# A change to a kernel

A Trainium2 kernel in raw Bass. Each change is traced through the code before it is run; then its result is given, and at the end why.

## The inputs

From the reference program:

~~~python
kernel_name = 'mk_gnn_preln_d1_gnn_r32_e59da9'
_drawn_inputs = setup_inputs
def setup_inputs(seed: int=0):
    np.random.seed(seed)
    _w = jnp.asarray
    def _rec_inputs():
        import jax
        import jax.numpy as jnp
        _gk = jax.random.key(seed)
        x = -0.0003713 + 1 * jax.random.normal(jax.random.fold_in(_gk, 1), (50000, 128), jnp.float32)
        src = jax.random.randint(jax.random.fold_in(_gk, 2), (25000,), 0, 50000, jnp.int32)
        dst = jax.random.randint(jax.random.fold_in(_gk, 3), (25000,), 0, 50000, jnp.int32)
        _o = jnp.argsort(dst, stable=True)
        src = src[_o]
        dst = dst[_o]
        edge_type_64 = jax.random.randint(jax.random.fold_in(_gk, 12), (25000,), 0, 64, jnp.int32)
        return (x, src, dst, edge_type_64)
    x, src, dst, edge_type_64 = _rec_inputs()
    def _L0_gnn_setup():
        import jax, jax.numpy as jnp
        import numpy as np
        N_HOPS = 3
        N_ENTITIES = 3125
        EMB = 128
        N_EDGES = 18750
        N_REL = 64
        key = jax.random.key(seed)
        k1, k2, k3, k4, k5, k6 = jax.random.split(key, 6)
        entity_emb = jax.random.normal(k1, (N_ENTITIES, EMB), dtype=jnp.float32)
        edge_emb = jax.random.normal(k2, (N_REL, EMB), dtype=jnp.float32)
        q_w = jax.random.normal(k3, (EMB, EMB), dtype=jnp.float32) * (1.0 / np.sqrt(EMB))
        k_w = jax.random.normal(k4, (EMB, EMB), dtype=jnp.float32) * (1.0 / np.sqrt(EMB))
        edge_index = jax.random.randint(k5, (2, N_EDGES), 0, N_ENTITIES, dtype=jnp.int64)
        edge_type = jax.random.randint(k6, (N_EDGES,), 0, N_REL, dtype=jnp.int64)
        return {'entity_emb': entity_emb, 'edge_emb': edge_emb, 'q_w': q_w, 'k_w': k_w, 'edge_index': edge_index, 'edge_type': edge_type, 'mess_dropout': 0}
    _L0_gnn_all = _L0_gnn_setup()
    _L0_gnn_in = {k: v for k, v in _L0_gnn_all.items() if k in ('edge_emb', 'q_w', 'k_w')}
    del _L0_gnn_all
    return {'x': x, 'src': src, 'dst': dst, 'edge_type_64': edge_type_64, 'L0_gnn_edge_emb': _L0_gnn_in['edge_emb'], 'L0_gnn_q_w': _L0_gnn_in['q_w'], 'L0_gnn_k_w': _L0_gnn_in['k_w']}
def setup_inputs(seed=0):
    import zlib
    import numpy as np
    out = dict(_drawn_inputs(seed))
    spreads = {}
    factors = {}
    for name, (base, spread) in spreads.items():
        noise = np.random.default_rng([zlib.crc32(name.encode()), seed]).standard_normal(out[name].shape)
        drawn = base * np.exp(spread * noise) if base else spread * noise
        out[name] = jnp.asarray(drawn.astype(out[name].dtype))
    for name, factor in factors.items():
        out[name] = (out[name] * factor).astype(out[name].dtype)
    return out
~~~

## The kernel

This version passes the check below. Parts that the changes do not touch are left out, as marked.

~~~python
from contextlib import ExitStack
import concourse.bass as bass
from concourse import mybir
F32 = mybir.dt.float32
I32 = mybir.dt.int32
U8 = mybir.dt.uint8
BF16 = mybir.dt.bfloat16
ALU = mybir.AluOpType
ACT = mybir.ActivationFunctionType
# ... lines 10 to 15 stand in the diff
Q = NT // 2
GT = 4
NG = NT // GT
NP = NG // 2
TS = 5
RS = 4
GH = NG // 2
NB = 5
LAG = NB + 1
DE = 16
NDE = 13
XE = 3
EROWS = P * DE
SC = 256
# ... lines 30 to 37 stand in the diff
EPS = 1e-5
PADKEY = 65536.0
NOSEG = 200.0
NTYPES_PAD = 64.0
LN_SUM, LN_DIF, LN_Q, LN_A, LN_Y, LN_RS, LN_NB = range(7)
# ... lines 43 to 50 left out
CARRY_AT = [SOFT_AT[h] + (h > 0) + -(-Q // PARTS[h]) + 1 for h in range(HOPS)]
# ... lines 52 to 54 left out
def sums_at(h, s):
    n = s - CARRY_AT[h]
    if n < 0 or s >= STEPS[h] - 1:
# ... lines 58 to 63 stand in the diff
def sums_before(h):
    return range(sums_first(h), min(sums_first(h) + 5, GH))
def sums_left(h):
    return range(sums_before(h).stop, GH)
def parts_left(h, j):
    left = sums_left(h)
    each = -(-Q // len(left))
    n = j - left.start
    return range(n * each, min((n + 1) * each, Q))
def gnn_kernel(nc, x, src, dst, etype, edge_emb, q_w, k_w, out):
    ctx = ExitStack()
    with ctx:
        def sb(name, shape, dt=F32):
            return ctx.enter_context(nc.sbuf_tensor(name, shape, dt))
        def sem(name):
            return ctx.enter_context(nc.semaphore(name))
        def dram(name, shape, dt=F32):
# ... lines 81 to 96 stand in the diff
        thT = sb("thT", [P, 2 * GT, D])
        wr = sb("wr", [P, 2 * GT, D])
        ohT = sb("ohT", [P, 2, GT * P])
        typ = sb("typ", [P, 2, GT * P], U8)
        junk = sb("junk", [P, GT, D], BF16)
        sqj = sb("sqj", [P, GT, D], BF16)
        ident = sb("ident", [P, P])
# ... lines 104 to 109 left out
        stats = sb("stats", [P, 4 * GT + DE, 6])
        lns = [sb(f"lns{u}", [P, 7, 4 * GT + DE]) for u in range(2)]
        dstats = stats[:, 0:DC, :]
        dlns = lns[0][:, :, 0:DC]
        minus1 = sb("minus1", [1, 1])
        onesr = sb("onesr", [1, P])
        gf = sb("gf", [Q, 2, R], BF16)
# ... lines 117 to 124 stand in the diff
        G_, WGF, WGB, GN, GNEG, WGFN, WGBN, GNNEG = range(8)
        lcol = sb("lcol", [P, NT])
        hidx = sb("hidx", [P, NT], I32)
        tidx = sb("tidx", [P, NT], I32)
        lidx = sb("lidx", [P, NT], I32)
        mfl = sb("mfl", [P, 2, NT], BF16)
        invc = sb("invc", [P, NT])
# ... lines 132 to 134 left out
        wcol = sb("wcol", [P, NT])
        wfl = sb("wfl", [P, Q, 2])
        bcg = sb("bcg", [P, 3, NT], BF16)
        ssq = sb("ssq", [P, 2, NB * GT])
        nwt = sb("nwt", [P, 4, NB * GT])
        nsc = sb("nsc", [P, NB * GT])
# ... lines 141 to 146 left out
        fxr = sb("fxr", [Q, 2, D])
# ... lines 148 to 155 left out
        flat = rt[:, :, :].rearrange("p n f -> p (n f)")
# ... lines 157 to 173 left out
        LH, LT, LS, LL, LF, LB, LSP = range(7)
        lx = [early(4 + k, P) for k in range(7)]
# ... lines 176 to 184 stand in the diff
        one_in = [hr[:, (2 + w) * GT:(3 + w) * GT, :] for w in range(2)]
        two_in = [hd[:, w * GT:(w + 1) * GT, :] for w in range(2)]
        ps = [ctx.enter_context(nc.psum_tensor(f"ps{i}", [P, GT, D], F32)) for i in range(8)]
        def bank(k):
            return ps[k][:, :, :].rearrange("p n f -> p (n f)")
        B_TR, B_KW, B_Z, B_REL, B_T, B_S = 0, 1, 2, 4, 5, 7
        S_LIN, S_ROW, S_CAR, S_W, S_FIX, S_COL = 0, 128, 328, 332, 200, 456
        def row(k):
            return bank(B_S)[0:1, S_ROW + k * Q:S_ROW + (k + 1) * Q]
        def col(k, n=P):
            return bank(B_S)[0:n, S_COL + k:S_COL + k + 1]
        s_ld = sem("s_ld")
        s_cl = sem("s_cl")
        s_const = sem("s_const")
        s_zero = sem("s_zero")
        s_z = sem("s_z")
        s_qT = sem("s_qT")
        s_qTs = sem("s_qTs")
        s_dve = sem("s_dve")
        s_srt = sem("s_srt")
        s_xp = sem("s_xp")
        s_go = sem("s_go")
        s_idx = sem("s_idx")
        s_wr = sem("s_wr")
        s_rd = sem("s_rd")
        s_bc = sem("s_bc")
        s_seg = sem("s_seg")
        s_segp = sem("s_segp")
# ... lines 213 to 217 left out
        s_cy = [sem(f"s_cy{b}") for b in range(2)]
        s_t = [sem(f"s_t{r}") for r in range(TS)]
# ... lines 220 to 225 left out
        s_rs = [sem(f"s_rs{r}") for r in range(RS)]
        s_rl = [sem(f"s_rl{r}") for r in range(RS)]
        s_ac = sem("s_ac")
        s_as = [sem(f"s_as{r}") for r in range(TS)]
        s_lc = [sem(f"s_lc{r}") for r in range(TS)]
        s_rt = sem("s_rt")
# ... lines 232 to 239 left out
        s_sq = sem("s_sq")
        s_nr = sem("s_nr")
        s_ag = sem("s_ag")
        s_cs = sem("s_cs")
        s_fl = [sem(f"s_fl{r}") for r in range(2)]
        s_sc = [sem(f"s_sc{r}") for r in range(RS)]
        s_xd = [sem(f"s_xd{u}") for u in range(2)]
        s_od = [sem(f"s_od{u}") for u in range(2)]
# ... lines 248 to 253 stand in the diff
        s_de = sem("s_de")
        s_pace = sem("s_pace")
        block = ctx.enter_context(nc.Block())
# ... lines 257 to 263 stand in the diff
            return g // n + 1
        def slot_total(r, n):
            return len(range(r, NG, n))
        def t_value(h, g):
            r = g % TS
            if h == 0:
                return 2 * GT * 16 * uses(g, TS)
            return (2 + h - 1) * GT * 16 * slot_total(r, TS) + GT * 16 * uses(g, TS)
        dense_at = {}
# ... lines 273 to 282 stand in the diff
            return a[r0:r0 + DROWS, :].rearrange("(p j) f -> p j f", p=P)
        def early_rows(a, c):
            return a[c * EROWS:(c + 1) * EROWS, :].rearrange("(p j) f -> p j f", p=P)
        @block.sync
        def _(sp):
            sp.wait_ge(s_zero, 1)
            for t, a in zip(raws, (src, dst, etype)):
                sp.dma_start(t[0:Q, 0:2 * R], a[0:E].rearrange("(p c) -> p c", c=2 * R)).then_inc(s_ld, 16)
# ... lines 291 to 293 left out
            sp.wait_ge(s_go, 1)
            sp.dma_start(hs_d[0:1].rearrange("(a b) -> a b", a=1), minus1[:, :]).then_inc(s_wr, 16)
            sp.dma_start(hs_d[1:32769].rearrange("(p c) -> p c", c=SC), kbuf[0]).then_inc(s_wr, 16)
            sp.dma_start(vs_d.rearrange("(p c) -> p c", c=SC), vbuf).then_inc(s_wr, 16)
            sp.wait_ge(s_wr, 48)
            hs_v = bass.AP(tensor=hs_d.tensor, offset=0, ap=[[R, Q], [R * Q, 2], [1, R + 2]])
# ... lines 300 to 308 stand in the diff
                    sp.wait_ge(s_oh, g - 1)
                sp.dma_start(typ[0:NREL, g % 2, :],
                             typ_d[g * GT * P:(g + 1) * GT * P].rearrange("(a b) -> a b", a=1).broadcast_to([NREL, GT * P])
# ... lines 312 to 314 left out
            def load_early(c):
                if c < NDE:
                    if c >= XE:
                        sp.wait_ge(s_oe[c % XE], 16 * (c // XE))
                    sp.dma_start(xe[c % XE], early_rows(x, c)).then_inc(s_xe[c % XE], 16)
# ... lines 320 to 328 stand in the diff
                if c >= 2:
                    sp.wait_ge(s_od[c % 2], 16 * (c // 2))
                sp.dma_start(xd[c % 2], dense_rows(x, c)).then_inc(s_xd[c % 2], 16)
            def store_out(c):
                sp.wait_ge(s_do, c + 1)
                if c == ND - 1:
                    sp.wait_ge(s_od[(c - 1) % 2], 16 * ((c - 1) // 2 + 1))
                sp.dma_start(dense_rows(out, c), xd[c % 2]).then_inc(s_od[c % 2], 16)
            def dense(what, h, s, back):
                if (what, h, s - back) in dense_at:
                    store_out(dense_at[what, h, s - back])
                if (what, h, s) in dense_at:
                    load_x(dense_at[what, h, s] + 1)
# ... lines 342 to 357 stand in the diff
                        load_last(j - LAG + 2)
                else:
                    if j >= LAG:
                        store_agg(h, j - LAG)
                    dense("sums", h, j, 1)
            for h in range(HOPS):
                if h > 0:
                    sp.wait_ge(s_cs, 16 * NG * h)
                    def load_rel(g):
                        if g < NG:
                            if g >= RS:
                                sp.wait_ge(s_rt, h * NG + g - RS + 1)
                            sp.dma_start(flat2(ring(relr, g, RS)), rel_d[g]).then_inc(s_rl[g % RS], 16)
                    def load_agg(g):
# ... lines 372 to 378 stand in the diff
                    load_rel(2)
                    load_rel(3)
                for s in range(STEPS[h]):
                    if h == 0:
                        load_early(s + 1)
                        if s + 1 < NU:
                            for g in UNITS[s + 1]:
                                load_types(g)
# ... lines 387 to 393 stand in the diff
                            for g in UNITS[s]:
                                sp.wait_ge(s_rele, g + 1)
                                sp.dma_start(rel_d[g], flat2(ring(relr, g, RS))).then_inc(s_rs[g % RS], 16)
                    else:
                        load_agg(s + 2)
                        load_rel(s + 4)
                        dense("edges", h, s, 2)
# ... lines 401 to 406 left out
                if h == 0:
                    for r in range(RS):
                        sp.wait_ge(s_rs[r], 16 * slot_total(r, RS))
                    for r in range(TS):
                        sp.wait_ge(s_as[r], 16 * slot_total(r, TS))
# ... lines 412 to 416 left out
                for j in range(GH, NG):
                    sums(h, j)
                if h < HOPS - 1:
                    for g in range(NG - LAG, NG):
                        store_agg(h, g)
                else:
# ... lines 423 to 429 stand in the diff
                sp.wait_ge(s_oe[u], 16 * len(range(u, NDE, XE)))
        @block.gpsimd
        def _(pool):
            G = nc.gpsimd
            def pool_wait(sem_, value):
                pool.wait_ge(sem_, value)
                pool.sem_inc(s_pace, 1)
            G.memset(ident[:, :], 1.0).then_inc(s_const, 1)
            G.iota(pcol[:, :], pattern=[[0, 1]], base=0, channel_multiplier=1,
                   allow_small_or_imprecise_dtypes=True).then_inc(s_const, 1)
            pool.wait_ge(s_const, 2)
            G.affine_select(ident[:, :], ident[:, :], pattern=[[1, P]], base=0, channel_multiplier=-1,
                            compare_op=ALU.is_equal, fill=0.0).then_inc(s_const, 1)
            for k in range(1, 8):
# ... lines 444 to 487 stand in the diff
            class Chain:
                at = 0
                def note(self, ins):
                    self.at = self.at + 1
                    ins.then_inc(s_dve, 1)
                def join(self):
                    dve.wait_ge(s_dve, self.at)
                def __call__(self, ins):
                    self.note(ins)
                    self.join()
            ch = Chain()
            ch.note(V.memset(raws[0], int(PADKEY)))
            ch.note(V.memset(raws[1], 0))
            ch(V.memset(raws[2], 0))
# ... lines 502 to 509 stand in the diff
                    ch.note(ins)
                    done = ch.at
                    if between:
                        between.pop(0)()
                    dve.wait_ge(s_dve, done)
# ... lines 515 to 540 left out
            def dense_out(c):
                dve.wait_ge(s_dh, c + 1)
                V.scalar_tensor_tensor(flat2(xd[c % 2]), flat2(hd), 3.0, flat2(xd[c % 2]), ALU.mult, ALU.add).then_inc(s_do, 1)
# ... lines 544 to 583 left out
            for k in range(1, LOGN + 1):
                apply_sign(kbuf[at], k - 1)
                apply_sign(kbuf[at], k)
                if k > 8:
                    dve.sem_inc(s_srt, 1)
# ... lines 589 to 596 left out
                    dve.sem_inc(s_srt, 1)
# ... lines 598 to 605 left out
            dve.sem_inc(s_go, 1)
            segs = [0]
            def to_pe():
                dve.sem_inc(s_seg, 1)
                segs[0] += 1
                dve.wait_ge(s_segp, segs[0])
# ... lines 612 to 626 left out
            dve.sem_inc(s_idx, 1)
            ch(V.tensor_scalar(vi, vi, NREL - 1, None, ALU.bitwise_and))
            ch(V.tensor_copy(ty8[:, :, 0:R], vi))
            dve.sem_inc(s_go, 1)
# ... lines 631 to 636 left out
            ch.note(V.tensor_scalar(seg0, gf[:, :, :], -1.0, 1.0, ALU.mult, ALU.add))
            ch(V.memset(seg0f, 1.0))
# ... lines 639 to 649 stand in the diff
            ch.note(V.memset(gf[:, :, 0:1], 0.0))
            ch(V.memset(gb[:, :, R - 1:R], 0.0))
            ch.note(V.tensor_scalar(gfn[:, :, :], gf[:, :, :], BIG, -BIG, ALU.mult, ALU.add))
            ch(V.tensor_scalar(gbn[:, :, :], gb[:, :, :], BIG, -BIG, ALU.mult, ALU.add))
            to_pe()
            flags = bank(4)[0:1, :]
            ch.note(V.tensor_copy(keyc[:, :], col(0, Q)))
# ... lines 657 to 712 left out
            def softmax(h, b):
                dve.wait_ge(s_att, h * NG + (b + 1) * GH)
# ... lines 715 to 740 left out
                V.tensor_tensor(wfl[:, :, 1], wcol[:, half], mfl[:, 1, half], ALU.mult).then_inc(s_wf, 1)
            def carries(h, b):
# ... lines 743 to 757 left out
                if b == 0 and h > 0:
                    dve.wait_ge(s_cy[1], 32 * h)
                if b == 1:
                    dve.wait_ge(s_cy[0], 32 * (h + 1))
                V.tensor_copy(fxr[:, :, :].rearrange("p k f -> p (k f)"), bank(B_S)[0:Q, S_FIX:S_FIX + 2 * D]).then_inc(s_fix, 1)
            def weights(h, j):
                if h == 0 and j == 0:
                    dve.wait_ge(s_bc, 16)
                if j >= 2:
# ... lines 767 to 800 stand in the diff
                    if (j - LAG) % NB == 0:
                        norms(h, (j - LAG) // NB)
                    scale(h, j - LAG)
                dense("sums", h, j, 1)
            def early_out(c):
                dve.wait_ge(s_he, c + 1)
                V.scalar_tensor_tensor(flat2(xe[c % XE]), flat2(he), 3.0, flat2(xe[c % XE]), ALU.mult, ALU.add).then_inc(s_de, 1)
# ... lines 808 to 812 left out
            def product(h, g):
                if h == 0:
                    if g == GH:
                        for u in range(XE):
                            dve.wait_ge(s_oe[u], 16 * len(range(u, NDE, XE)))
                    dve.wait_ge(s_rele, g + 1)
# ... lines 819 to 828 stand in the diff
                def score(t):
                    if t == 0:
# ... lines 831 to 833 left out
                        if h > 0:
                            dve.wait_ge(s_lc[g % TS], 16 * ((h - 1) * slot_total(g % TS, TS) + uses(g, TS)))
                    z = bank(B_Z + 2 * (g % 2) + t // 2)[:, (t % 2) * 2 * D:(t % 2) * 2 * D + D] if wide else ps[B_Z + g % 2][:, t, :]
# ... lines 837 to 843 stand in the diff
                return [lambda t=t: score(t) for t in range(GT)]
            for h in range(HOPS):
                for s in range(STEPS[h]):
                    if h == 0:
                        unit = UNITS[s] if s < NU else []
                        old = UNITS[s - 1] if 0 < s <= NU else []
                        older = UNITS[s - 2] if s > 1 else []
                        for i, g in enumerate(unit):
# ... lines 852 to 859 stand in the diff
                                ch.note(V.bn_stats(stats[:, 4 * GT + t, :], xe[s % XE][:, t, :]))
                        ch.join()
# ... lines 862 to 896 left out
                for j in range(NG - NB, NG):
                    scale(h, j)
                if h < HOPS - 1:
                    dve.wait_ge(s_ag, h * NG + GH + 1)
                    to_pe()
                    ch(V.tensor_copy(ucol[:, :], col(1)))
                    to_pe()
                    ch(V.tensor_copy(qwT[:, D:D + 1], col(2)))
        @block.scalar
# ... lines 906 to 912 stand in the diff
            A.copy(qwT[:, 0:D], ps[7][:, 0, :]).then_inc(s_qTs, 1)
            def relu_rows(ln, n0, src_, dst_, n):
                for t in range(n):
                    ins = A.activation(dst_[:, t, :], src_[:, t, :], ACT.Relu, bias=ln[:, LN_NB, n0 + t:n0 + t + 1],
                                       scale=ln[:, LN_RS, n0 + t:n0 + t + 1])
                return ins
            def turned(h, g):
# ... lines 920 to 922 left out
                A.copy(rtT[:, (g % 2) * GT:(g % 2 + 1) * GT, :], ps[B_TR][:, :, :]).then_inc(s_rtTs, 1)
            def tanh(h, g):
# ... lines 925 to 927 left out
                A.activation(thT[:, (g % 2) * GT:(g % 2 + 1) * GT, :], ps[B_KW][:, :, :], ACT.Tanh).then_inc(s_th, 1)
            def related(g):
                act.wait_ge(s_rel, g + 1)
                if g >= RS:
                    act.wait_ge(s_rs[g % RS], 16 * (g // RS))
                    act.wait_ge(s_rt, g - RS + 1)
                A.copy(ring(relr, g, RS), ps[B_REL][:, :, :]).then_inc(s_rele, 1)
# ... lines 935 to 942 left out
            def exps(h, b):
# ... lines 944 to 946 left out
                A.activation(seg_x[:, :], seg_x[:, :], ACT.Exp).then_inc(s_expd, 1)
            def sums(h, j):
                n0 = h * NG + j
                act.wait_ge(s_T, n0 + 1)
                if j >= 2 * NB and j % NB == 0:
                    act.wait_ge(s_ag, n0 - 2 * NB + 1)
                if n0 > 0:
                    act.wait_ge(s_sq, GT * n0)
# ... lines 955 to 965 stand in the diff
                        unit = UNITS[s] if s < NU else []
                        old = UNITS[s - 1] if 0 < s <= NU else []
# ... lines 968 to 974 left out
                        if unit:
# ... lines 976 to 978 left out
                            for i, g in enumerate(unit):
                                relu_rows(lns[s % 2], i * GT, ring(tr, g, TS), ring(tr, g, TS), GT)
                                ins = relu_rows(lns[s % 2], (2 + i) * GT, ring(xr, g, TS), ring(hr, g, RS), GT)
                            ins.then_inc(s_lh, 1)
                        if s < NDE:
                            if s > 0:
                                act.wait_ge(s_de, s)
                            relu_rows(lns[s % 2], 4 * GT, xe[s % XE], he, DE).then_inc(s_he, 1)
# ... lines 987 to 1002 left out
        def _(pe):
            T = nc.tensor
            pe.wait_ge(s_const, 3)
            pe.wait_ge(s_cl, 48)
            T.transpose(ps[7][:, 0, :], qw[:, :], ident[:, :]).then_inc(s_qT, 1)
            for i in range(NPH):
                for way, (kk, vv) in enumerate(((kbuf[0], vbuf), (kT[0], vT))):
                    pe.wait_ge(s_srt, 2 * i + way + 1)
                    for c in range(2):
                        T.transpose(ps[0][:, c, :], kk[:, c * P:(c + 1) * P], ident[:, :])
                        ins = T.transpose(ps[1][:, c, :], vv[:, c * P:(c + 1) * P], ident[:, :])
                    ins.then_inc(s_xp, 1)
# ... lines 1015 to 1018 left out
            def to_tiles(lin_, out_):
                for b in range(2):
                    ins = T.transpose(out_[:, b * Q:(b + 1) * Q], lin_[:, b, :], ident[0:Q, 0:Q])
# ... lines 1022 to 1025 left out
            to_tiles(lx[LH], bank(0)[:, 0:NT]).then_inc(s_segp, 1)
            asked()
            T.matmul(col(0, Q), onesr[:, 0:Q], hp[0:1, 1, 1:2], start=True, stop=True)
            for k in range(2):
                for b in range(2):
                    ins = T.transpose(bank(4)[0:1, k * NT + b * Q:k * NT + (b + 1) * Q], gcol[:, k, b:b + 1], ident[0:Q, 0:Q])
            ins.then_inc(s_segp, 1)
# ... lines 1033 to 1039 left out
            T.matmul(bank(6)[:, 0:NT], onesr[:, :], erow[:, G_, :], start=True, stop=True).then_inc(s_segp, 1)
            def whole_segments():
                asked()
                T.transpose(row(0), seg_f[:, R - 1:R], ident[0:Q, 0:Q])
                T.transpose(row(1), seg_b[:, 0:1], ident[0:Q, 0:Q]).then_inc(s_segp, 1)
                asked()
                for k in range(2):
                    ins = T.transpose(bank(B_S)[0:Q, S_CAR + k:S_CAR + k + 1], rcar[k][:, :], ident[0:1, 0:1])
                ins.then_inc(s_segp, 1)
            def to_columns():
                asked()
                T.transpose(bank(B_S)[:, S_W:S_W + Q], wlin[:, :], ident[0:Q, 0:Q]).then_inc(s_segp, 1)
            for b in range(2):
                whole_segments()
                to_columns()
            def turn(h, g):
                pe.wait_ge(s_rt, h * NG + g + 1)
# ... lines 1057 to 1063 stand in the diff
                if h * NG + g > 0:
                    pe.wait_ge(s_th, h * NG + g)
                T.matmul(bank(B_KW), kw[:, :], flat2(rtT[:, (g % 2) * GT:(g % 2 + 1) * GT, :]), start=True, stop=True).then_inc(s_rg, 1)
            def back(h, g):
                wide = h > 0 and g < GH
                pe.wait_ge(s_th, h * NG + g + 1)
                if g >= 2:
                    pe.wait_ge(s_att, h * NG + g - (0 if g == GH else 1))
                for t in range(GT):
                    th = thT[:, (g % 2) * GT + t, :]
                    if wide:
                        z = bank(B_Z + 2 * (g % 2) + t // 2)[:, (t % 2) * 2 * D:(t % 2) * 2 * D + D + 1]
                        ins = T.matmul(z, th, qwT[:, :], start=True, stop=True)
                    else:
                        ins = T.matmul(ps[B_Z + g % 2][:, t, :], th, qwT[:, 0:D], start=True, stop=True)
                ins.then_inc(s_zz, 1)
            def relations(g):
# ... lines 1081 to 1083 left out
                for t in range(GT):
                    ins = T.matmul(ps[B_REL][:, t, :], ohT[0:NREL, g % 2, t * P:(t + 1) * P], emb[:, :], start=True, stop=True)
                ins.then_inc(s_rel, 1)
            def softmax(b):
                asked()
                T.transpose(bank(B_S)[0:Q, S_LIN:S_LIN + P], att[:, b * Q:(b + 1) * Q], ident[:, :]).then_inc(s_segp, 1)
# ... lines 1090 to 1092 left out
            def parts(h, b, some):
                if not len(some):
                    return
                if some[0] == 0:
                    pe.wait_ge(s_wf, 2 * h + b + 1)
# ... lines 1098 to 1104 stand in the diff
                asked()
                for k in range(2):
                    ins = T.transpose(bank(B_S)[0:Q, S_FIX + k * D:S_FIX + (k + 1) * D], cT[:, k, :], ident[:, :])
                ins.then_inc(s_segp, 1)
            def sums(h, j):
                if j % GH == 0:
                    pe.wait_ge(s_cy[j // GH], 32 * (h + 1))
                pe.wait_ge(s_w, h * NG + j + 1)
# ... lines 1113 to 1119 stand in the diff
                    for j in sums_at(h, s - 1):
                        sums(h, j)
# ... lines 1122 to 1147 left out
                for j in sums_left(h):
                    parts(h, 1, parts_left(h, j))
                    sums(h, j)
                carries()
                for j in range(GH, NG):
# ... lines 1153 to 1159 stand in the diff
def kernel(**inputs):
    import numpy as _np
# ... lines 1162 to 1174 left out
~~~

## The check

Each version is built for the chip and then run in the instruction-level simulator with its race detector on. The run must end, and the outputs must be finite and agree with the reference within bounds. A version can fail by a data race, a semaphore race, a deadlock, NaN or inf, wrong values, a read of memory that it has not written, or a refusal by the build. The simulator fills memory that was never written with NaN and refuses most reads of bytes that still belong to an earlier tile.

## Change 1, to the kernel above

~~~diff
--- before.py
+++ after.py
@@ -10,6 +10,7 @@
 N, E, D, NREL = 50000, 25000, 128, 64
 HOPS = 3
 R = 125
+DP = 129
 NT = E // R
 P = 128
 NS = NT * P
@@ -30,8 +31,8 @@
 LOGN = 15
 DC = 8
 DROWS = P * DC
-ZC = 1000
-NZ = N * D // (P * ZC)
+ZP, ZC = 80, 5375
+NZ = N * DP // (ZP * ZC)
 ND = -(-(N - NDE * EROWS) // DROWS)
 BIG = 2.0e38
 LOWEST = -1.0e38
@@ -58,6 +59,8 @@
         return range(0)
     if h == 0:
         return range(min(2 * n, GH), min(2 * n + 2, GH))
+    if h == 1:
+        return range(min(n, GH), min(n + 1, GH))
     return range(n // 2, n // 2 + 1) if n % 2 == 1 else range(0)
 def sums_first(h):
     return sum(len(sums_at(h, s)) for s in range(STEPS[h]))
@@ -81,16 +84,16 @@
             return nc.dram_tensor(name, shape, dt, kind="Internal").ap()
         hs_d = dram("hs_d", [32768 + 128])
         vs_d = dram("vs_d", [32768])
-        lid_d = dram("lid_d", [NS], U8)
+        lid_d = dram("lid_d", [E], U8)
         typ_d = dram("typ_d", [NS], U8)
-        ntab_d = dram("ntab_d", [N, D])
+        ntab_d = dram("ntab_d", [N, DP])
         rel_d = dram("rel_d", [NG, P, GT * D])
-        acc_d = dram("acc_d", [NG, P, GT * D])
-        agg_d = [dram(f"agg{k}_d", [NG, P, GT * D]) for k in range(HOPS - 1)]
-        rt = sb("rt", [P, NT, D])
-        segbc = sb("segbc", [P, NT, P], U8)
-        tr = sb("tr", [P, TS * GT, D])
-        xr = sb("xr", [P, TS * GT, D])
+        acc_d = dram("acc_d", [NG, P, GT * DP])
+        agg_d = [dram(f"agg{k}_d", [GT + NS, DP]) for k in range(HOPS - 1)]
+        rt = sb("rt", [P, NT, DP])
+        segbc = sb("segbc", [P, NT, R], U8)
+        tr = sb("tr", [P, TS * GT, DP])
+        xr = sb("xr", [P, TS * GT, DP])
         relr = sb("relr", [P, RS * GT, D])
         hr = sb("hr", [P, RS * GT, D])
         rtT = sb("rtT", [P, 2 * GT, D])
@@ -117,8 +120,6 @@
         gb = sb("gb", [Q, 2, R], BF16)
         gfn = sb("gfn", [Q, 2, R], BF16)
         gbn = sb("gbn", [Q, 2, R], BF16)
-        lid8 = sb("lid8", [Q, 2, P], U8)
-        ty8 = sb("ty8", [Q, 2, P], U8)
         gcol = sb("gcol", [Q, 2, 2])
         keyc = sb("keyc", [Q, 1])
         rows = sb("rows", [1, 8, NT], BF16)
@@ -176,9 +177,12 @@
         seg0, seg0f, seg0n = (early(11 + k, R) for k in range(3))
         erow = flat[0:1, 40 * SC:40 * SC + 5 * NT].rearrange("p (k n) -> p k n", k=5)
         whrow = erow[:, 4, :]
-        xe = [rt[:, Q + w * DE:Q + (w + 1) * DE, :] for w in range(XE)]
-        he = rt[:, Q + XE * DE:Q + (XE + 1) * DE, :]
-        zeros = thT[:, :, :].rearrange("p n f -> p (n f)")[:, 0:ZC]
+        lid8 = flat[0:Q, 47 * SC:47 * SC + 64].bitcast(U8)[:, 0:2 * R].rearrange("p (b r) -> p b r", b=2)
+        ty8 = flat[0:Q, 48 * SC:48 * SC + 64].bitcast(U8).rearrange("p (b r) -> p b r", b=2)
+        upper = flat[:, Q * DP:NT * DP]
+        xe = [upper[:, w * DE * D:(w + 1) * DE * D].rearrange("p (n f) -> p n f", f=D) for w in range(XE)]
+        he = upper[:, XE * DE * D:(XE + 1) * DE * D].rearrange("p (n f) -> p n f", f=D)
+        zeros = upper[0:ZP, 0:ZC]
         xd = [hr[:, w * DC:(w + 1) * DC, :] for w in range(2)]
         hd = ohT[:, :, :].rearrange("p u (t f) -> p (u t) f", f=D)
         base_in = [hr[:, w * GT:(w + 1) * GT, :] for w in range(2)]
@@ -248,6 +252,7 @@
         s_dln = sem("s_dln")
         s_dh = sem("s_dh")
         s_do = sem("s_do")
+        s_num = sem("s_num")
         s_xe = [sem(f"s_xe{u}") for u in range(XE)]
         s_oe = [sem(f"s_oe{u}") for u in range(XE)]
         s_he = sem("s_he")
@@ -257,7 +262,13 @@
         def tiles(g):
             return slice(g * GT, (g + 1) * GT)
         def ring(buf, g, n):
-            return buf[:, (g % n) * GT:(g % n + 1) * GT, :]
+            return buf[:, (g % n) * GT:(g % n + 1) * GT, 0:D]
+        def ring_rows(buf, g, n):
+            return flat2(buf[:, (g % n) * GT:(g % n + 1) * GT, :])
+        def edge_rows(g):
+            return rt[:, g * GT:(g + 1) * GT, 0:D]
+        def slot_rows(table, g):
+            return table[GT + g * GT * P:GT + (g + 1) * GT * P, :].rearrange("(p i) f -> p (i f)", p=P)
         def flat2(ap):
             return ap.rearrange("p n f -> p (n f)")
         def uses(g, n):
@@ -273,10 +284,9 @@
         chunks = iter(range(ND))
         for k in range(8):
             dense_at["sums", 0, GH + 3 * k] = next(chunks)
-        for k in range(7):
-            dense_at["edges", 1, 3 * k] = next(chunks)
-        for k in range(8):
-            dense_at["sums", 1, GH + 3 * k] = next(chunks)
+        for h, n in ((1, 7), (2, 8)):
+            for k in range(n):
+                dense_at["edges", h, 3 * k] = next(chunks)
         assert next(chunks, None) is None
         def dense_rows(a, c):
             r0 = min(NDE * EROWS + c * DROWS, N - DROWS)
@@ -300,9 +310,9 @@
             sp.dma_start(hp, hs_v).then_inc(s_rd, 16)
             sp.dma_start(vl, vs_d[0:E].rearrange("(b q r) -> q b r", b=2, r=R)).then_inc(s_rd, 16)
             sp.wait_ge(s_go, 2)
-            sp.dma_start(typ_d.rearrange("(b q r) -> q b r", b=2, r=P), ty8[:, :, :]).then_inc(s_wr, 16)
+            sp.dma_start(typ_d.rearrange("(b q r) -> q b r", b=2, r=P), ty8).then_inc(s_wr, 16)
             sp.wait_ge(s_go, 3)
-            sp.dma_start(lid_d.rearrange("(b q r) -> q b r", b=2, r=P), lid8[:, :, :]).then_inc(s_wr, 16)
+            sp.dma_start(lid_d.rearrange("(b q r) -> q b r", b=2, r=R), lid8).then_inc(s_wr, 16)
             sp.wait_ge(s_wr, 80)
             def load_types(g):
                 if g >= 2:
@@ -320,9 +330,10 @@
             def store_early(c):
                 sp.wait_ge(s_de, c + 1)
                 sp.dma_start(early_rows(out, c), xe[c % XE]).then_inc(s_oe[c % XE], 16)
+            sp.wait_ge(s_z, 16 * (NZ + 1))
             load_early(0)
             sp.dma_start(segbc[:, :, :].rearrange("p n f -> p (n f)"),
-                         lid_d[:].rearrange("(a b) -> a b", a=1).broadcast_to([P, NS])).then_inc(s_bc, 16)
+                         lid_d[:].rearrange("(a b) -> a b", a=1).broadcast_to([P, E])).then_inc(s_bc, 16)
             def load_x(c):
                 if c >= ND:
                     return
@@ -342,16 +353,18 @@
             def carries(h, b):
                 sp.wait_ge(s_fix, 2 * h + b + 1)
                 for k in range(2):
-                    sp.dma_start(rt[R + k:R + k + 1, b * Q:(b + 1) * Q, :], fxr[:, k, :]).then_inc(s_cy[b], 16)
+                    sp.dma_start(rt[R + k:R + k + 1, b * Q:(b + 1) * Q, 0:D], fxr[:, k, :]).then_inc(s_cy[b], 16)
             def load_last(g):
                 if g >= 2:
                     sp.wait_ge(s_ag, (HOPS - 1) * NG + g - 1)
-                sp.dma_start(flat2(base_in[g % 2]), acc_d[g]).then_inc(s_fl[g % 2], 16)
-                sp.dma_start(flat2(one_in[g % 2]), agg_d[0][g]).then_inc(s_fl[g % 2], 16)
-                sp.dma_start(flat2(two_in[g % 2]), agg_d[1][g]).then_inc(s_fl[g % 2], 16)
+                def rows_of(a):
+                    return a.rearrange("p (i f) -> p i f", f=DP)[:, :, 0:D]
+                sp.dma_start(base_in[g % 2], rows_of(acc_d[g])).then_inc(s_fl[g % 2], 16)
+                sp.dma_start(one_in[g % 2], rows_of(slot_rows(agg_d[0], g))).then_inc(s_fl[g % 2], 16)
+                sp.dma_start(two_in[g % 2], rows_of(slot_rows(agg_d[1], g))).then_inc(s_fl[g % 2], 16)
             def store_agg(h, g):
                 sp.wait_ge(s_ag, h * NG + g + 1)
-                sp.dma_start(agg_d[h][g], flat2(rt[:, tiles(g), :])).then_inc(s_cs, 16)
+                sp.dma_start(slot_rows(agg_d[h], g), flat2(rt[:, tiles(g), :])).then_inc(s_cs, 16)
             def sums(h, j):
                 if h == HOPS - 1:
                     if j >= LAG - 2:
@@ -372,7 +385,7 @@
                         if g < NG:
                             if g >= TS:
                                 sp.wait_ge(s_att, h * NG + g - TS + 1)
-                            sp.dma_start(flat2(ring(xr, g, TS)), agg_d[h - 1][g]).then_inc(s_lc[g % TS], 16)
+                            sp.dma_start(ring_rows(xr, g, TS), slot_rows(agg_d[h - 1], g)).then_inc(s_lc[g % TS], 16)
                     for g in range(2):
                         load_rel(g)
                         load_agg(g)
@@ -387,7 +400,7 @@
                         if 0 < s <= NU:
                             for g in UNITS[s - 1]:
                                 sp.wait_ge(s_ac, g + 1)
-                                sp.dma_start(acc_d[g], flat2(ring(xr, g, TS))).then_inc(s_as[g % TS], 16)
+                                sp.dma_start(acc_d[g], ring_rows(xr, g, TS)).then_inc(s_as[g % TS], 16)
                         if 0 < s <= NDE:
                             store_early(s - 1)
                         if s < NU:
@@ -423,7 +436,7 @@
                     for g in range(NG - LAG + 2, NG):
                         load_last(g)
             for r in range(RS):
-                sp.wait_ge(s_sc[r], HOPS * 16 * GT * slot_total(r, RS))
+                sp.wait_ge(s_sc[r], 2 * 16 * GT * slot_total(r, RS))
             for u in range(2):
                 sp.wait_ge(s_od[u], 16 * len(range(u, ND, 2)))
             for u in range(XE):
@@ -444,44 +457,58 @@
                 G.iota(sgn[k], pattern=[[0, SC >> (k + 1)], [-2, 2], [0, 1 << k]], base=1, channel_multiplier=0,
                        allow_small_or_imprecise_dtypes=True).then_inc(s_const, 1)
             G.iota(pbits[:, 8:9], pattern=[[0, 1]], base=0, channel_multiplier=1).then_inc(s_const, 1)
-            def fetch(buf, g, t, table, idx, done):
-                G.indirect_dma_start(out=buf[:, (g % TS) * GT + t, :], out_offset=None, in_=table[:, :],
-                                     in_offset=bass.IndirectOffsetOnAxis(ap=idx[:, g * GT + t:g * GT + t + 1], axis=0)
-                                     ).then_inc(done, 16)
+            G.memset(zeros, 0.0).then_inc(s_zero, 1)
+            def fetch(row, n, table, idx, done):
+                G.indirect_dma_start(out=row, out_offset=None, in_=table[:, :],
+                                     in_offset=bass.IndirectOffsetOnAxis(ap=idx[:, n:n + 1], axis=0)).then_inc(done, 16)
+            def number(b):
+                G.iota(rt[:, b * Q:(b + 1) * Q, D:D + 1].rearrange("p (g i) f -> p g (i f)", i=GT), pattern=[[GT * P, GH], [1, GT]],
+                       base=GT + b * GH * GT * P, channel_multiplier=GT, allow_small_or_imprecise_dtypes=True).then_inc(s_num, 1)
+            def scatter(h, g, table, width):
+                pool_wait(s_ag, h * NG + g + 1)
+                for t in range(GT):
+                    n = g * GT + t
+                    G.indirect_dma_start(out=table[:, :], out_offset=bass.IndirectOffsetOnAxis(ap=lidx[:, n:n + 1], axis=0),
+                                         in_=rt[:, n, 0:width], in_offset=None, bounds_check=N - 1,
+                                         oob_is_err=False).then_inc(s_sc[g % RS], 16)
             pool_wait(s_idx, 1)
             for g in range(NG):
                 if g >= TS:
                     pool_wait(s_rt, g - TS + 1)
                     pool_wait(s_as[g % TS], 16 * (g // TS))
                 for t in range(GT):
-                    fetch(tr, g, t, x, tidx, s_t[g % TS])
-                    fetch(xr, g, t, x, hidx, s_t[g % TS])
-            pool_wait(s_z, 16 * NZ)
-            for h in range(HOPS):
-                c0 = h * NG
-                if h > 0:
-                    for r in range(RS):
-                        pool_wait(s_sc[r], 16 * GT * slot_total(r, RS) * h)
-                    for g in range(NG):
-                        if g >= TS:
-                            pool_wait(s_rt, c0 + g - TS + 1)
-                        for t in range(GT):
-                            fetch(tr, g, t, ntab_d, tidx, s_t[g % TS])
-                    if h < HOPS - 1:
-                        for g in range(NG - TS, NG):
-                            pool_wait(s_t[g % TS], t_value(h, g))
-                if h == HOPS - 1:
-                    for u in range(2):
-                        pool_wait(s_od[u], 16 * len(range(u, ND, 2)))
-                    for u in range(XE):
-                        pool_wait(s_oe[u], 16 * len(range(u, NDE, XE)))
-                for g in range(NG):
-                    pool_wait(s_ag, c0 + g + 1)
-                    for t in range(GT):
-                        G.indirect_dma_start(out=(out if h == HOPS - 1 else ntab_d)[:, :],
-                                             out_offset=bass.IndirectOffsetOnAxis(ap=lidx[:, g * GT + t:g * GT + t + 1], axis=0),
-                                             in_=rt[:, g * GT + t, :], in_offset=None, bounds_check=N - 1,
-                                             oob_is_err=False).then_inc(s_sc[g % RS], 16)
+                    k = (g % TS) * GT + t
+                    fetch(tr[:, k, 0:D], g * GT + t, x, tidx, s_t[g % TS])
+                    fetch(xr[:, k, 0:D], g * GT + t, x, hidx, s_t[g % TS])
+                if g == GH + TS:
+                    number(0)
+            pool_wait(s_z, 16 * (NZ + 1))
+            pool_wait(s_num, 1)
+            for g in range(NG):
+                if g == GH:
+                    pool_wait(s_rt, NG)
+                    number(1)
+                    pool_wait(s_num, 2)
+                scatter(0, g, ntab_d, DP)
+            for r in range(RS):
+                pool_wait(s_sc[r], 16 * GT * slot_total(r, RS))
+            for g in range(NG):
+                if g >= TS:
+                    pool_wait(s_rt, NG + g - TS + 1)
+                for t in range(GT):
+                    fetch(tr[:, (g % TS) * GT + t, :], g * GT + t, ntab_d, tidx, s_t[g % TS])
+            pool_wait(s_cs, 2 * 16 * NG)
+            for g in range(NG):
+                if g >= TS:
+                    pool_wait(s_rt, 2 * NG + g - TS + 1)
+                for t in range(GT):
+                    fetch(tr[:, (g % TS) * GT + t, :], g * GT + t, agg_d[1], tidx, s_t[g % TS])
+            for u in range(2):
+                pool_wait(s_od[u], 16 * len(range(u, ND, 2)))
+            for u in range(XE):
+                pool_wait(s_oe[u], 16 * len(range(u, NDE, XE)))
+            for g in range(NG):
+                scatter(2, g, out, D)
         @block.vector
         def _(dve):
             V = nc.vector
@@ -502,8 +529,8 @@
             dve.sem_inc(s_zero, 1)
             ch.note(V.memset(minus1[:, :], -1.0))
             ch.note(V.memset(onesr[:, :], 1.0))
-            ch(V.memset(zeros, 0.0))
-            dve.sem_inc(s_zero, 1)
+            ch.note(V.memset(xr[:, :, D:D + 1], 0.0))
+            ch.join()
             def layer_norm(st, ln, n, s_out, between=()):
                 between = list(between)
                 def step(ins):
@@ -639,11 +666,11 @@
             ch.note(V.memset(seg0[:, :, 0:1], 0.0))
             ch(V.memset(seg0f[:, :, 0:1], 0.0))
             ch(V.tensor_tensor_scan(seg0n.rearrange(fl2), seg0f.rearrange(fl2), seg0.rearrange(fl2), 0.0, ALU.mult, ALU.add))
+            V.tensor_copy(lid8, seg0n).then_inc(s_go, 1)
             ch.note(V.tensor_copy(lx[LS][:, :, 0:R], seg0n))
             ch.note(V.memset(lx[LS][:, :, R:R + 1], 0.0))
             ch.note(V.tensor_copy(lx[LS][:, :, R + 1:R + 2], seg0n[:, :, R - 1:R]))
             ch(V.memset(lx[LS][:, :, R + 2:P], NOSEG))
-            V.tensor_copy(lid8[:, :, :], lx[LS]).then_inc(s_go, 1)
             ch.note(V.scalar_tensor_tensor(lx[LL][:, :, 0:R], gb[:, :, :], PADKEY, cur, ALU.mult, ALU.add))
             ch.note(V.tensor_tensor(lx[LF][:, :, 0:R], cur, first.to_broadcast([Q, 2, R]), ALU.is_equal))
             ch(V.tensor_tensor(lx[LB][:, :, 0:R], cur, last_.to_broadcast([Q, 2, R]), ALU.is_equal))
@@ -767,34 +794,34 @@
                     dve.wait_ge(s_T, h * NG + j - 1)
                 for t in range(GT):
                     n = j * GT + t
-                    ins = V.tensor_scalar(wr[:, (j % 2) * GT + t, :], segbc[:, n, :], lcol[:, n:n + 1], wcol[:, n:n + 1],
+                    ins = V.tensor_scalar(wr[:, (j % 2) * GT + t, 0:R], segbc[:, n, :], lcol[:, n:n + 1], wcol[:, n:n + 1],
                                           ALU.is_equal, ALU.mult)
                 ins.then_inc(s_w, 1)
             def norms(h, i):
                 dve.wait_ge(s_nr, h * NG + NB * (i + 1))
-                v, y, a, z = (nwt[:, k, :] for k in range(4))
-                ch(V.tensor_scalar(v, ssq[:, i % 2, :], 1e-30, None, ALU.max))
+                v, y, a, z = (nwt[0:R, k, :] for k in range(4))
+                ch(V.tensor_scalar(v, ssq[0:R, i % 2, :], 1e-30, None, ALU.max))
                 ch(V.tensor_scalar(y.bitcast(I32), v.bitcast(I32), -0.5, RSQRT_BITS, ALU.mult, ALU.add))
                 for k in range(3):
                     ch(V.scalar_tensor_tensor(a, y, -0.5, y, ALU.mult, ALU.mult))
                     ch(V.tensor_tensor(a, a, v, ALU.mult))
                     ch(V.scalar_tensor_tensor(z, a, 1.5, y, ALU.add, ALU.mult))
                     y, z = z, y
-                ch(V.scalar_tensor_tensor(nsc[:, :], y, 1e12, invc[:, i * NB * GT:(i + 1) * NB * GT], ALU.min, ALU.mult))
+                ch(V.scalar_tensor_tensor(nsc[0:R, :], y, 1e12, invc[0:R, i * NB * GT:(i + 1) * NB * GT], ALU.min, ALU.mult))
             def scale(h, j):
                 u = j % NB
                 if h < HOPS - 1:
-                    V.tensor_tensor(rt[:, tiles(j), :], rt[:, tiles(j), :],
-                                    nsc[:, u * GT:(u + 1) * GT].unsqueeze(2).to_broadcast([P, GT, D]), ALU.mult).then_inc(s_ag, 1)
+                    V.tensor_tensor(edge_rows(j)[0:R], edge_rows(j)[0:R],
+                                    nsc[0:R, u * GT:(u + 1) * GT].unsqueeze(2).to_broadcast([R, GT, D]), ALU.mult).then_inc(s_ag, 1)
                     return
                 dve.wait_ge(s_fl[j % 2], 48 * (j // 2 + 1))
                 for t in range(GT):
                     n = j * GT + t
-                    ch.note(V.scalar_tensor_tensor(rt[:, n, :], rt[:, n, :], nsc[:, u * GT + t:u * GT + t + 1], base_in[j % 2][:, t, :],
-                                                   ALU.mult, ALU.add))
+                    ch.note(V.scalar_tensor_tensor(rt[0:R, n, 0:D], rt[0:R, n, 0:D], nsc[0:R, u * GT + t:u * GT + t + 1],
+                                                   base_in[j % 2][0:R, t, :], ALU.mult, ALU.add))
                 ch.join()
-                ch(V.tensor_tensor(rt[:, tiles(j), :], rt[:, tiles(j), :], one_in[j % 2], ALU.add))
-                V.tensor_tensor(rt[:, tiles(j), :], rt[:, tiles(j), :], two_in[j % 2], ALU.add).then_inc(s_ag, 1)
+                ch(V.tensor_tensor(edge_rows(j)[0:R], edge_rows(j)[0:R], one_in[j % 2][0:R], ALU.add))
+                V.tensor_tensor(edge_rows(j)[0:R], edge_rows(j)[0:R], two_in[j % 2][0:R], ALU.add).then_inc(s_ag, 1)
             def sums(h, j):
                 weights(h, j)
                 if j >= LAG:
@@ -819,10 +846,11 @@
                 else:
                     dve.wait_ge(s_t[g % TS], t_value(h, g))
                     dve.wait_ge(s_rl[g % RS], 16 * ((h - 1) * slot_total(g % RS, RS) + uses(g, RS)))
-                V.tensor_tensor(rt[:, tiles(g), :], ring(tr, g, TS), ring(relr, g, RS), ALU.mult).then_inc(s_rt, 1)
+                if h == 1:
+                    V.tensor_copy(tidx[:, tiles(g)], tr[:, (g % TS) * GT:(g % TS + 1) * GT, D])
+                V.tensor_tensor(edge_rows(g), ring(tr, g, TS), ring(relr, g, RS), ALU.mult).then_inc(s_rt, 1)
             def base_rows(g):
-                V.scalar_tensor_tensor(flat2(ring(xr, g, TS)), flat2(ring(hr, g, RS)), 3.0, flat2(ring(xr, g, TS)),
-                                       ALU.mult, ALU.add).then_inc(s_ac, 1)
+                V.scalar_tensor_tensor(ring(xr, g, TS), ring(hr, g, RS), 3.0, ring(xr, g, TS), ALU.mult, ALU.add).then_inc(s_ac, 1)
             def scores(h, g):
                 left, n = (hr, RS) if h == 0 else (xr, TS)
                 wide = h > 0 and g < GH
@@ -837,7 +865,7 @@
                     if wide and t % 2 == 0:
                         V.tensor_copy(att2[:, g * GT + t:g * GT + t + 2],
                                       bank(B_Z + 2 * (g % 2) + t // 2).rearrange("p (n f) -> p n f", n=2)[:, :, D])
-                    ins = V.scalar_tensor_tensor(junk[:, t, :], z, 1.0, left[:, (g % n) * GT + t, :],
+                    ins = V.scalar_tensor_tensor(junk[:, t, :], z, 1.0, left[:, (g % n) * GT + t, 0:D],
                                                  ALU.mult, ALU.mult, accum_out=att[:, g * GT + t:g * GT + t + 1])
                     if t == GT - 1:
                         ins.then_inc(s_att, 1)
@@ -852,8 +880,8 @@
                             dve.wait_ge(s_t[g % TS], t_value(0, g))
                             for t in range(GT):
                                 j = (g % TS) * GT + t
-                                ch.note(V.bn_stats(stats[:, i * GT + t, :], tr[:, j, :]))
-                                ch.note(V.bn_stats(stats[:, (2 + i) * GT + t, :], xr[:, j, :]))
+                                ch.note(V.bn_stats(stats[:, i * GT + t, :], tr[:, j, 0:D]))
+                                ch.note(V.bn_stats(stats[:, (2 + i) * GT + t, :], xr[:, j, 0:D]))
                         if s < NDE:
                             dve.wait_ge(s_xe[s % XE], 16 * (s // XE + 1))
                             for t in range(DE):
@@ -906,7 +934,8 @@
         def _(act):
             A = nc.scalar
             act.wait_ge(s_zero, 2)
-            zt = ntab_d.rearrange("n f -> (n f)").rearrange("(z p c) -> z p c", p=P, c=ZC)
+            act.dma_start(agg_d[1][0:GT, :], zeros[0:GT, 0:DP]).then_inc(s_z, 16)
+            zt = ntab_d.rearrange("n f -> (n f)").rearrange("(z p c) -> z p c", p=ZP, c=ZC)
             for z in range(NZ):
                 act.dma_start(zt[z], zeros).then_inc(s_z, 16)
             act.wait_ge(s_qT, 1)
@@ -955,11 +984,10 @@
                 for t in range(GT):
                     n = j * GT + t
                     k = (j % NB) * GT + t
-                    A.activation(sqj[:, t, :], ps[B_T + j % 2][:, t, :], ACT.Square, scale=invc[:, n:n + 1],
-                                 accum_out=ssq[:, j // NB % 2, k:k + 1]).then_inc(s_sq, 1)
-                A.copy(rt[:, tiles(j), :], ps[B_T + j % 2][:, :, :]).then_inc(s_nr, 1)
+                    A.activation(sqj[0:R, t, :], ps[B_T + j % 2][0:R, t, :], ACT.Square, scale=invc[0:R, n:n + 1],
+                                 accum_out=ssq[0:R, j // NB % 2, k:k + 1]).then_inc(s_sq, 1)
+                A.copy(edge_rows(j)[0:R], ps[B_T + j % 2][0:R, :, :]).then_inc(s_nr, 1)
                 dense_in("sums", h, j)
-            act.wait_ge(s_z, 16 * NZ)
             for h in range(HOPS):
                 for s in range(STEPS[h]):
                     if h == 0:
@@ -1057,7 +1085,7 @@
                 if h * NG + g > 0:
                     pe.wait_ge(s_rtTs, h * NG + g)
                 for t in range(GT):
-                    ins = T.transpose(ps[B_TR][:, t, :], rt[:, g * GT + t, :], ident[:, :])
+                    ins = T.transpose(ps[B_TR][:, t, :], rt[:, g * GT + t, 0:D], ident[:, :])
                 ins.then_inc(s_rtT, 1)
             def keys(h, g):
                 pe.wait_ge(s_rtTs, h * NG + g + 1)
@@ -1098,7 +1126,7 @@
                     if b == 1:
                         T.matmul(col(0), onesr[:, :], cell[:, C_G:C_G + 1], start=True, stop=True)
                 for n in some:
-                    ins = T.matmul(bank(B_S)[:, 2 * n:2 * n + 2], rt[:, b * Q + n, :], wfl[:, n, :], start=True, stop=True)
+                    ins = T.matmul(bank(B_S)[:, 2 * n:2 * n + 2], rt[:, b * Q + n, 0:D], wfl[:, n, :], start=True, stop=True)
                 if some[-1] == Q - 1:
                     ins.then_inc(s_part, 1)
             def carries():
@@ -1113,7 +1141,7 @@
                 if h * NG + j >= 2:
                     pe.wait_ge(s_nr, h * NG + j - 1)
                 for t in range(GT):
-                    ins = T.matmul(ps[B_T + j % 2][:, t, :], wr[:, (j % 2) * GT + t, :], rt[:, j * GT + t, :], start=True, stop=True)
+                    ins = T.matmul(ps[B_T + j % 2][0:R, t, :], wr[:, (j % 2) * GT + t, 0:R], rt[:, j * GT + t, 0:D], start=True, stop=True)
                 ins.then_inc(s_T, 1)
             for h in range(HOPS):
                 for s in range(STEPS[h]):
@@ -1153,7 +1181,7 @@
                     sums(h, j)
                 if h < HOPS - 1:
                     asked()
-                    T.matmul(col(1), rt[:, Q, :], ident[:, 0:1], start=True, stop=True).then_inc(s_segp, 1)
+                    T.matmul(col(1), rt[:, Q, 0:D], ident[:, 0:1], start=True, stop=True).then_inc(s_segp, 1)
                     asked()
                     T.matmul(col(2), qw[:, :], ucol[:, :], start=True, stop=True).then_inc(s_segp, 1)
 _INS = ['x', 'src', 'dst', 'edge_type_64', 'L0_gnn_edge_emb', 'L0_gnn_q_w', 'L0_gnn_k_w']
~~~

### Trace

1. Hunks in order.
   - Constants: DP=129, ZP=80, ZC=5375, NZ=N*DP/(ZP*ZC).
   - Schedule: `sums_at` gains an `h == 1` case.
   - DRAM: lid_d becomes [E], ntab_d [N, DP], acc_d has DP rows, agg_d becomes [GT+NS, DP].
   - SBUF: rt, tr and xr get 129 columns and segbc R columns. lid8 and ty8 move into `flat`. xe, he and zeros move into `upper`.
   - New semaphore s_num. Helpers ring (0:D), ring_rows, edge_rows, slot_rows. Dense chunks of hop 1's sums move to the hop 2 edges.
   - SP: s_z wait before `load_early(0)`, new store and load views, s_sc total of two hops.
   - Pool: zeros memset incrementing s_zero, number(), scatter(), hop 2 gathers from agg_d[1].
   - DVE: zeros memset and its s_zero increment removed, xr column D zeroed, lid8 written from seg0n, R-row norms and scale, tidx rewritten in hop 1.
   - ACT: zero rows for agg_d[1], R-row activations, s_z wait removed.
   - PE: operand slices 0:D and 0:R.

2. Zero fill. N*DP = 6450000 and ZP*ZC = 430000, so NZ = 15 exactly. `upper` has 100*129 = 12900 columns, more than 5375. The s_z increments are 15+1 DMAs, and both waits ask for `16 * (NZ + 1)`, the whole count. `load_early(0)` comes after it on SP, so xe is not overwritten while zeros is still being read. he is written by ACT only after an x load, hence after the same wait. This closes.

3. Who signals zeros? Pool: `G.memset(zeros, 0.0).then_inc(s_zero, 1)`. DVE keeps, after the three raws memsets joined by `ch`, `dve.sem_inc(s_zero, 1)`. The second DVE increment is gone. So s_zero now receives one increment from Pool and one from DVE.

4. Waiters on s_zero. ACT: `act.wait_ge(s_zero, 2)` needs both, which is sound. SP: `sp.wait_ge(s_zero, 1)` and then `sp.dma_start(t[0:Q, 0:2 * R], ...)` into raws[0..2]. That wait is meant to say that DVE's memsets of raws are finished.
   Can the value 1 come from Pool alone? Pool reaches its memset after ident, affine_select and the sgn and pbits iotas. Its only wait in the printed lines is `pool.wait_ge(s_const, 2)`, on Pool's own increments. Nothing orders Pool's memset after DVE's increment, or DVE's increment before Pool's. The engines run independently, as the Trainium skill states in "Trainium Architecture — The Big Picture". In the old text both increments came from DVE in program order, so 1 could only mean the raws memsets. Now either one satisfies the wait.
   If Pool's comes first, the loads into raws are unordered with `V.memset(raws[0], int(PADKEY))`, and source indices could be overwritten by padding. Pool has more work in front, so in usual timing DVE probably comes first; values may survive, but the ambiguity remains on every schedule.

5. Could an unseen line order them? Lines 444 to 487 and 502 to 509 stand in the diff, and none waits on DVE before Pool's memset. This is a finding: a semaphore wait that two unordered increments can meet.

6. Number column. `number(b)` gives GT + b*12800 + g*512 + i + 4p. `slot_rows` gives row GT + g*512 + p*4 + i. For g=0, p=0, i=0 both are 4. For g=30, p=1, i=2 the number is 4+12800+5*512+2+4 = 15370, and the row is 4+15360+4+2 = 15370. The maximum of 25603 is exact in fp32.

7. number(1) against SP. Pool: `pool_wait(s_rt, NG)` after scatter(0, 24), which waits for s_ag 25, then the iota into rt[:, 100:200, 128]. SP: `store_agg(0, 25)` waits for s_ag 26 and reads `flat2(rt[:, tiles(g), :])`, which includes column 128 of tiles 100 to 103. Does SP wait on s_num? The name is new and only Pool waits on it. DVE's scale(0, 25) does not wait for it either. So the iota's write and the store's read of the same words have no order: a second finding, a data race. If the store wins for late tiles, column D there lies past the 8192 columns of xe and he, and may never have been written. agg_d[0]'s column D goes only into xr's column D, which no printed compute reads.

8. number(0) is issued at g=30 after `pool_wait(s_rt, 26)`. DVE waits for later fetches (g≥31) before scaling, but whether those DMAs imply the iota's completion is not established: Pool itself adds `pool_wait(s_num, 1)` before scattering.

9. tidx in hop 1. DVE copies `tr[..., D]` to tidx after s_t for that g, when the gather using those indices has landed. Hop 2 gathers wait for `s_cs >= 2*16*NG`, the total of both hops' stores, each behind s_ag; hop 1's last store is behind s_ag 100 and so behind every DVE copy. Nodes with no scatter keep 0 and read the zero row. Closed.

10. Sums on R rows. The matmul has lhsT `wr[:, ..., 0:R]`, contracts 128 partitions and outputs 125 of them. ACT reads 0:R, and norms and scale use 0:R. Rows 125 to 127 of rt stay finite from the product and carries. s_sc totals two hops, matching scatters for hops 0 and 2. The dense chunks number 8+7+8 = 23, as before.

11. Weighing. At least two ordering faults stand. The s_zero one lies at the very start: SP's first wait can be met by Pool's increment or DVE's, with nothing ordering the two. Step 7's rt column D race comes only in the second half of hop 0. The first is present on every schedule and is met earlier. The forecast is a failure as a semaphore race on s_zero, with a data race as the next likely label.

Verdict before the run: it fails with a semaphore race (chance of passing: 8 in 100).

### Result

The version failed with a semaphore race.

~~~text
SemaphoreRace: SP (I-53) waits for semaphore $103 s_zero >= 1, which can be met by Pool (I-1343) (incremented it to 1) and also by DVE (I-5542) (incremented it to 2): on hardware the wait may pass after either.
~~~

## Trying a fix

Step 4 found it: SP (I-53) accepts `s_zero` at 1 from Pool (I-1343) or DVE (I-5542). The repair here puts Pool's increment after DVE's. Step 7's unordered column also needs a cure, so `store_agg` here waits on `s_num` in hop 0.

~~~diff
--- before.py
+++ after.py
@@ -365,4 +365,6 @@
             def store_agg(h, g):
                 sp.wait_ge(s_ag, h * NG + g + 1)
+                if h == 0:
+                    sp.wait_ge(s_num, g // GH + 1)
                 sp.dma_start(slot_rows(agg_d[h], g), flat2(rt[:, tiles(g), :])).then_inc(s_cs, 16)
             def sums(h, j):
@@ -458,4 +460,5 @@
                        allow_small_or_imprecise_dtypes=True).then_inc(s_const, 1)
             G.iota(pbits[:, 8:9], pattern=[[0, 1]], base=0, channel_multiplier=1).then_inc(s_const, 1)
+            pool.wait_ge(s_zero, 1)
             G.memset(zeros, 0.0).then_inc(s_zero, 1)
             def fetch(row, n, table, idx, done):
~~~

Pool's increment now follows DVE's, so 1 can mean only the memsets of `raws`, and 2 still means both. The `s_num` waits order each numbering before the stores that read it. They could deadlock, but `number(1)` needs only `s_ag` 25 and every hop 0 product, both reached before SP stores group 25. A hidden race in the moved buffers or left-out lines is the larger risk. Chance of passing: 72 in 100.

The patched version passed the check.

The run confirms that both hunks together pass the check; it does not test the `s_num` hunk alone, and the patched version was not run on a chip. This is a cure. It gives up the overlap of Pool's `G.memset(zeros, 0.0)` with DVE's memsets of `raws`, and SP's store of group 25 now waits until Pool has issued the scatters of groups 0 to 24 and finished `number(1)`. A separate semaphore for `zeros` would keep the first overlap.

## Why change 1 failed

Before the change both increments of `s_zero` came from DVE in program order, so 1 could only follow the memsets of `raws`. The same wait line was protected by that alone.

The rule that the message applies is that a wait must not be meetable by either of two unordered increments. An increment that the wait did not count is safe when it is ordered after the wait, or after the increment that the wait counted; the patch supplies the second order.

A chip could give wrong results: the loads may start before the memsets finish, and `int(PADKEY)` or 0 may then overwrite loaded indices (not run).

The trace in hindsight. The forecast was right, and steps 3 and 4 decided it: one increment from Pool, one from DVE, and an SP wait for 1.

Step 4 has a false guess: "in usual timing DVE probably comes first". In the run Pool's increment came first.

The second fault, step 7's unordered `number(1)` and `store_agg(0, 25)`, was not reached by the failing run, so no message confirms it. In the patched version `store_agg` waits for `s_num` 2 from g = 25 on. It waits for 1 at g = 0 to 24, which covers the doubt about `number(0)` that step 8 left open.

To carry over. When a memset and its increment move to another engine, list every wait on that semaphore, and check that each low value can still be reached only by the increment whose work that wait protects.
